# Causal attention with a gated token-shift feed-forward block, four batches

A Trainium2 kernel in raw Bass, and a series of changes to it. Each change is traced through the code, then its result is given.

For each of four batches the kernel normalises `x`, runs causal attention in four groups of four heads, adds the result to `x`, normalises again and applies a gated squared-ReLU mix. A first score pass finds row maxima on VectorE. A second pass folds the negated maxima into the matmul, ScalarE writes the exponentials to `probs`, and TensorE sums them with `va` into `acc`. `rounds` pipelines this as one opening phase, a loop of three trips with four phases each, three final phases and a tail per engine. Semaphore counts alone order the engines: the PSUM bank `shared` passes from use to use by `bank_full` and `bank_read`, and the stores of `y` are counted on `out_done`.

## The inputs

The reference program's inputs, by name, type and shape:

~~~text
L0_attn_x: float32 [4, 1024, 128]
L0_attn_W_qkv: float32 [16, 128, 24]
L0_attn_W_out: float32 [16, 8, 128]
L0_ffn_W_r: float32 [128, 128]
L0_ffn_W_k: float32 [128, 128]
L0_ffn_W_v: float32 [128, 128]
L0_ffn_mu_r: float32 [128]
L0_ffn_mu_k: float32 [128]
~~~

## The kernel

This version passes the check below.

~~~python
import concourse.bass as bass
import concourse.mybir as mybir
from contextlib import ExitStack
F32 = mybir.dt.float32
BF16 = mybir.dt.bfloat16
ALU = mybir.AluOpType
ACT = mybir.ActivationFunctionType
AX = mybir.AxisListType
B, S, D, N, H = 4, 1024, 128, 16, 8
T = S // 128
GH = 4
GROUPS = N // GH
HALF = S // 2
PARTS = 3
QK_ROWS = 96
ALL_ROWS = QK_ROWS + PARTS
VW = 32
CHUNKS = 36
AHEAD = 12
LAG = 3
RING = 3
PSLOTS = 12
SCALE = H ** -0.5
EPS = 1e-5
LOW = -1e30
QK_DMAS = 2 * PARTS * PARTS
def _pass2():
    chunks = []
    for half in range(2):
        base, t0 = half * HALF, half * 4
        for i in range(t0):
            chunks += [[(h, i, base, 512, 0)] for h in range(GH)]
        chunks += [[(h, t0, base, 512, 0)] for h in range(GH)]
        chunks += [[(h, t0 + 1, base + 128, 384, 0), (h, t0 + 3, base + 384, 128, 384)] for h in range(GH)]
        chunks += [[(h, t0 + 2, base + 256, 256, 256 * (h % 2)) for h in (p, p + 1)] for p in (0, 2)]
    return chunks
PASS2 = _pass2()
SET_ENDS = [3, 7, 9, 13, 17, 21, 25, 29, 33, 35]
SETS = len(SET_ENDS)
HALF_SETS = 3
DIAGONAL = {c: 0 for c in (0, 1, 2, 3, 26, 27, 28, 29)}
DIAGONAL |= {c: 3 for c in (4, 5, 6, 7, 30, 31, 32, 33)}
DIAGONAL |= {c: 2 for c in (8, 9, 34, 35)}
MASKS = len(DIAGONAL)
def masks_until(c):
    return sum(x <= c for x in DIAGONAL)
def set_of(c):
    return next(k for k, e in enumerate(SET_ENDS) if e >= c)
def pieces_of_set(k):
    first = SET_ENDS[k - 1] + 1 if k else 0
    found = {}
    for c in range(first, SET_ENDS[k] + 1):
        for h, i, q0, n, at in PASS2[c]:
            found.setdefault((i, q0, n), []).append((h, c, at))
    return [(i, q0, n, hs) for (i, q0, n), hs in found.items()]
def _pass1():
    chunks = [[(h, j, 0, 512, 0, None)] for j in range(4, 8) for h in range(GH)]
    chunks += [[(h, 3, 0, 512, 0, 384)] for h in range(GH)]
    chunks += [[(h, 7, 512, 512, 0, 384)] for h in range(GH)]
    for t0 in (0, 4):
        k0 = 128 * t0
        chunks += [[(h, t0, k0, 128, 0, 0), (h, t0 + 2, k0, 384, 128, 384)] for h in range(GH)]
    for t0 in (0, 4):
        k0 = 128 * t0
        chunks += [[(h, t0 + 1, k0, 256, 256 * (h % 2), 256 * (h % 2) + 128) for h in (p, p + 1)] for p in (0, 2)]
    return chunks
PASS1 = _pass1()
OT_LAST, OT_FIRST, MAX_ROW = ("out, 2nd half of the group before", 5), ("out, 1st half", 15), ("max", 26)
PROJECT = [("xT0", 17), ("xT1", 19), ("qk0", 21), ("qk1", 23), ("qk2", 28), ("qk3", 30), ("v0", 32), ("v1", 34)]
MIX = [("xT0", 20), ("xT1", 22), ("r0", 27), ("r1", 28), ("k0", 29), ("k1", 30), ("v0", 32), ("v1", 33), ("y0", 34), ("y1", 35)]
SETUP_USES = ["w_out", "w_t", "xT0", "xT1", "qk0", "qk1", "qk2", "qk3", "v0", "v1", "max"]
def uses_of(off, project, mix, first=False, last=False):
    uses = [] if first else [OT_LAST]
    uses += [OT_FIRST] + ([] if last else [MAX_ROW]) + (PROJECT if project else []) + (MIX if mix else [])
    uses.sort(key=lambda u: u[1])
    return {name: (n, step) for n, (name, step) in enumerate(uses)}
FIRST_USES = len(SETUP_USES) + 2
ROUND_USES = 11 + 3 + 3 + 13
USES_BEFORE = {0: -2, 1: 0, 2: 11, 3: 14, 4: 17}
class Phase:
    def __init__(self, i, off, project=False, mix=False, first=False, last=False, eng=None, products=None):
        self.i, self.off, self.project, self.mix = i, off, project, mix
        self.eng, self.products = eng, products
        self.first, self.last = first, last
        self.final = isinstance(i, int) and i == LAST_ROUND
        self.slot = off % GROUPS
        self.uses = uses_of(off, project, mix, first, last)
        self.steps = {step: name for name, (_, step) in self.uses.items()}
        self.before = {1: 0, 2: 3, 3: 6}[off] if self.final else USES_BEFORE[off]
    def per_round(self, each, more):
        if isinstance(self.i, int):
            return self.i * each + more
        if each not in self.products:
            self.products[each] = self.eng.snap(self.i * each)
        return self.products[each] + more
    def count(self, per_group, more):
        return self.per_round(GROUPS * per_group, self.off * per_group + more)
    def fills(self, ahead):
        return self.per_round(16 * QK_DMAS, 16 * QK_DMAS * ((self.off + ahead) // GROUPS + 1))
    def use(self, name):
        return self.per_round(ROUND_USES, FIRST_USES + self.before + self.uses[name][0])
    def first_pass(self, step):
        n = step + AHEAD
        ahead, r = 1 + n // CHUNKS, n % CHUNKS
        if self.last or (self.final and self.off + ahead >= GROUPS):
            return None
        return ahead, (self.off + ahead) % GROUPS, r
LAST_ROUND = B - 1
def build(nc, x, w_qkv, w_out, w_r, w_k, w_v, mu_r, mu_k, out):
    nc.disable_value_cache = True
    ctx = ExitStack()
    with ctx:
        def sb(name, shape, dt=F32):
            return ctx.enter_context(nc.sbuf_tensor(name, shape, dt))
        def ps(name):
            return ctx.enter_context(nc.psum_tensor(name, [128, 512], F32))
        def sem(name):
            return ctx.enter_context(nc.semaphore(name))
        qa = sb("qa", [128, GROUPS, GH, S], BF16)
        ka = sb("ka", [128, GROUPS, GH, S], BF16)
        va = sb("va", [128, GROUPS, T, GH, VW])
        probs = sb("probs", [128, PSLOTS, 512])
        q_parts = sb("q_parts", [128, PARTS, S], BF16)
        k_parts = sb("k_parts", [128, PARTS, S], BF16)
        v_all = sb("v_all", [128, T, D])
        x_ln = sb("x_ln", [128, T, D])
        x1 = sb("x1", [128, T, D])
        att = sb("att", [128, T, D])
        xn = sb("xn", [128, T, D])
        xT = sb("xT", [128, 1 + S])
        scaled = sb("scaled", [128, S])
        xr = sb("xr", [128, S])
        xk = sb("xk", [128, S])
        gate = sb("gate", [128, S])
        k_relu = sb("k_relu", [128, S])
        k_act = sb("k_act", [128, S])
        yT = sb("yT", [128, S])
        y = sb("y", [128, T, D])
        rest = sb("rest", [128, 2, 512])
        oT = sb("oT", [128, 512])
        inv = sb("inv", [128, 4, GH])
        inv_w = sb("inv_w", [128, 4, GH])
        part_max = sb("part_max", [128, GH, T, 3])
        far_max = sb("far_max", [128, GH, 4])
        q_max = sb("q_max", [128, GH * T])
        neg_rest = sb("neg_rest", [GH * T, 128])
        neg_parts = sb("neg_parts", [GH * T, PARTS, 128], BF16)
        stats = sb("stats", [128, T, 6])
        mean_var = sb("mean_var", [128, T, 2])
        var_eps = sb("var_eps", [128, T])
        rstd = sb("rstd", [128, T])
        shift = sb("shift", [128, T])
        minus_half = sb("minus_half", [128, T])
        w_all = sb("w_all", [128, N, 3 * H])
        wq = sb("wq", [128, D])
        wk = sb("wk", [128, D])
        wv = sb("wv", [128, D])
        wo = sb("wo", [128, D])
        w_sum = sb("w_sum", [128, D])
        w_mix = sb("w_mix", [128, 3, D])
        w_mixT = sb("w_mixT", [128, 3, D])
        mu = sb("mu", [128, 2])
        one_less_mu = sb("one_less_mu", [128, 2])
        ident = sb("ident", [128, 128])
        ident_bf = sb("ident_bf", [128, 128], BF16)
        causal = sb("causal", [128, 128], BF16)
        ones = sb("ones", [128, 128])
        bank2 = [ps(f"scores2_{n}") for n in range(RING)]
        bank1 = [ps(f"scores1_{n}") for n in range(RING)]
        acc = ps("acc")
        shared = ps("shared")
        x_in = sem("x_in")
        w_in = sem("w_in")
        x1_in = sem("x1_in")
        qk_in = [sem(f"qk_in{n}") for n in range(GROUPS)]
        rows_in = sem("rows_in")
        out_done = sem("out_done")
        pool_setup = sem("pool_setup")
        consts_ready = sem("consts_ready")
        zeroed = sem("zeroed")
        w_ready = sem("w_ready")
        bn_done = sem("bn_done")
        stats_ready = sem("stats_ready")
        norm_step = sem("norm_step")
        xn_ready = sem("xn_ready")
        bank_full = sem("bank_full")
        bank_read = sem("bank_read")
        hi_ready = sem("hi_ready")
        mid_ready = sem("mid_ready")
        lo_ready = sem("lo_ready")
        v_ready = sem("v_ready")
        s1_full = sem("s1_full")
        s1_read = sem("s1_read")
        far_done = sem("far_done")
        max_ready = sem("max_ready")
        split_step = sem("split_step")
        parts_ready = sem("parts_ready")
        s2_full = sem("s2_full")
        exp_done = sem("exp_done")
        masked = sem("masked")
        sets_done = sem("sets_done")
        acc_read = sem("acc_read")
        inv_step = sem("inv_step")
        att_ready = sem("att_ready")
        scaled_r = sem("scaled_r")
        mixed = sem("mixed")
        gate_ready = sem("gate_ready")
        act_ready = sem("act_ready")
        y_ready = sem("y_ready")
        values_cleared = sem("values_cleared")
        pool_passed = sem("pool_passed")
        dve_passed = sem("dve_passed")
        block = ctx.enter_context(nc.Block())
        def wait_apart(eng, sem, value):
            eng.wait_ge(sem, value)
            if not isinstance(value, int):
                eng.sem_inc(pool_passed if eng is nc.gpsimd else dve_passed, 1)
        def rounds(eng, phase):
            phase(Phase(0, 0, first=True))
            with eng.Fori(0, B - 1) as i:
                multiples = {}
                phase(Phase(i, 1, project=True, eng=eng, products=multiples))
                phase(Phase(i, 2, eng=eng, products=multiples))
                phase(Phase(i, 3, eng=eng, products=multiples))
                phase(Phase(i, 4, mix=True, eng=eng, products=multiples))
            for off in (1, 2, 3):
                phase(Phase(LAST_ROUND, off, last=off == 3))
        last_use = LAST_ROUND * ROUND_USES + FIRST_USES + 3 + 3 + 2
        TAIL_USES = {name: last_use + n for n, name in enumerate([OT_LAST[0]] + [m for m, _ in MIX])}
        SETUP = {name: n for n, name in enumerate(SETUP_USES)}
        @block.sync
        def _(sp):
            def load_qk(slot):
                rows = slice(32 * slot, 32 * slot + 32)
                for i in range(PARTS):
                    for j in range(PARTS):
                        at = (PARTS * i + j) * H
                        sp.dma_start(qa[at:at + H, slot, :, :], q_parts[rows, i, :]).then_inc(qk_in[slot], 16)
                        sp.dma_start(ka[at:at + H, slot, :, :], k_parts[rows, j, :]).then_inc(qk_in[slot], 16)
            def load_rows(slot):
                for a in range(PARTS):
                    dst = qa[QK_ROWS + a:QK_ROWS + a + 1, slot, :, :].rearrange("a h (j s) -> a (h j) s", s=128)
                    sp.dma_start(dst, neg_parts[:, a, :]).then_inc(rows_in, 16)
            sp.sem_inc(out_done, 16)
            sp.dma_start(x_ln[:, :, :], x[0].rearrange("(p h) d -> p h d", h=T)).then_inc(x_in, 16)
            sp.dma_start(w_all[:, :, :], w_qkv.rearrange("n d e -> d n e")).then_inc(w_in, 16)
            sp.dma_start(wo[:, :], w_out.rearrange("n h d -> (n h) d")).then_inc(w_in, 16)
            for n, w in enumerate((w_r, w_k, w_v)):
                sp.dma_start(w_mix[:, n, :], w[:, :]).then_inc(w_in, 16)
            for n, m in enumerate((mu_r, mu_k)):
                sp.dma_start(mu[:, n:n + 1], m.rearrange("(d o) -> d o", o=1)).then_inc(w_in, 16)
            sp.wait_ge(zeroed, 3)
            sp.wait_ge(lo_ready, 4)
            load_qk(0)
            load_qk(1)
            sp.wait_ge(parts_ready, 1)
            load_rows(0)
            def phase(f):
                if f.project:
                    sp.wait_ge(xn_ready, f.per_round(2, 1))
                    nxt = x[bass.ds(f.i + 1, 1)]
                    sp.dma_start(x_ln[:, :, :], nxt.rearrange("b (p h) d -> p (b h) d", h=T)).then_inc(x_in, 16)
                if not (f.final and f.off >= 2):
                    slot = (f.off + 2) % GROUPS
                    if not f.first:
                        if f.off >= 2:
                            sp.wait_ge(s2_full, f.count(CHUNKS, -CHUNKS))
                        sp.wait_ge(lo_ready, f.per_round(4, 8 if f.off in (2, 3, 4) else 4))
                    load_qk(slot)
                if f.off == 3:
                    if f.final:
                        sp.wait_ge(y_ready, 2 * LAST_ROUND)
                        src = x[LAST_ROUND:LAST_ROUND + 1]
                    else:
                        src = x[bass.ds(f.i, 1)]
                    sp.dma_start(x1[:, :, :], src.rearrange("b (p h) d -> p (b h) d", h=T)).then_inc(x1_in, 16)
                if MAX_ROW[0] in f.uses:
                    sp.wait_ge(parts_ready, f.count(1, 2))
                    load_rows((f.off + 1) % GROUPS)
                if f.mix:
                    sp.wait_ge(y_ready, f.per_round(2, 2))
                    dst = out[bass.ds(f.i, 1)].rearrange("b (p h) d -> p (b h) d", h=T)
                    sp.dma_start(dst, y[:, :, :]).then_inc(out_done, 16)
            rounds(sp, phase)
            dst = out[LAST_ROUND].rearrange("(p h) d -> p h d", h=T)
            for u in range(2):
                sp.wait_ge(y_ready, 2 * LAST_ROUND + u + 1)
                sp.dma_start(dst[:, 4 * u:4 * u + 4, :], y[:, 4 * u:4 * u + 4, :]).then_inc(out_done, 16)
            sp.wait_ge(out_done, 16 * (B + 2))
        @block.gpsimd
        def _(pool):
            g = nc.gpsimd
            g.memset(ident[:, :], 0.0).then_inc(pool_setup, 1)
            g.memset(ident_bf[:, :], 0.0).then_inc(pool_setup, 1)
            g.memset(causal[:, :], 0.0).then_inc(pool_setup, 1)
            g.memset(minus_half[:, :], -0.5).then_inc(pool_setup, 1)
            g.memset(ones[:, :], 1.0).then_inc(consts_ready, 1)
            wait_apart(pool, pool_setup, 4)
            for m in (ident, ident_bf):
                g.affine_select(out=m[:, :], in_=m[:, :], compare_op=ALU.not_equal, fill=1.0, base=0,
                                pattern=[[-1, 128]], channel_multiplier=1).then_inc(consts_ready, 1)
            g.affine_select(out=causal[:, :], in_=causal[:, :], compare_op=ALU.is_ge, fill=LOW, base=0,
                            pattern=[[-1, 128]], channel_multiplier=1).then_inc(consts_ready, 1)
            def normalise(src, ln):
                wait_apart(pool, stats_ready, ln + 1)
                g.tensor_tensor(rstd[:, :], var_eps[:, :], minus_half[:, :], ALU.pow).then_inc(norm_step, 1)
                wait_apart(pool, norm_step, ln * 3 + 1)
                g.tensor_tensor(shift[:, :], mean_var[:, :, 0], rstd[:, :], ALU.mult).then_inc(norm_step, 1)
                wait_apart(pool, norm_step, ln * 3 + 2)
                g.tensor_scalar(shift[:, :], shift[:, :], -1.0, 1.0, ALU.mult, ALU.mult).then_inc(norm_step, 1)
                wait_apart(pool, norm_step, ln * 3 + 3)
                for h in range(T):
                    last = g.tensor_scalar(xn[:, h, :], src[:, h, :], rstd[:, h:h + 1], shift[:, h:h + 1],
                                           ALU.mult, ALU.add)
                last.then_inc(xn_ready, 1)
            def third_part(side, half, n):
                dst = (q_parts, k_parts)[side]
                cols = slice(HALF * half, HALF * half + HALF)
                wait_apart(pool, mid_ready, n + 1)
                g.tensor_tensor(dst[:, 2, cols], rest[:, half, :], dst[:, 1, cols], ALU.subtract).then_inc(lo_ready, 1)
            def place_values(slot):
                src = v_all[:, :, 32 * slot:32 * slot + 32].rearrange("p t (n h) -> p t n h", h=H)
                g.tensor_copy(va[:, slot, :, :, 0:H], src).then_inc(v_ready, 1)
            normalise(x_ln, 0)
            for n in range(4):
                third_part(n // 2, n % 2, n)
            wait_apart(pool, values_cleared, 1)
            wait_apart(pool, bank_read, SETUP["v1"] + 1)
            place_values(0)
            place_values(1)
            def scale_x(done):
                for side in range(2):
                    if side:
                        wait_apart(pool, mixed, done + 1)
                    g.tensor_scalar(scaled[:, :], xT[:, 1:1 + S], mu[:, side:side + 1], 1.0,
                                    ALU.mult, ALU.mult).then_inc(scaled_r, 1)
            def square_k(half, use):
                cols = slice(HALF * half, HALF * half + HALF)
                wait_apart(pool, bank_read, use + 1)
                g.tensor_tensor(k_act[:, cols], k_relu[:, cols], k_relu[:, cols], ALU.mult).then_inc(act_ready, 1)
            def phase(f):
                if not (f.final and f.off >= 2):
                    if f.off >= 2:
                        wait_apart(pool, sets_done, f.count(SETS, -SETS))
                    place_values((f.off + 2) % GROUPS)
                for step in range(CHUNKS):
                    if step in DIAGONAL:
                        wait_apart(pool, exp_done, f.count(CHUNKS, step + 1))
                        blocks = probs[:, step % PSLOTS, :].rearrange("p (a c) -> p a c", c=128)
                        blocks = blocks[:, 0:4:DIAGONAL[step], :] if DIAGONAL[step] else blocks[:, 0:1, :]
                        g.affine_select(out=blocks, in_=blocks, compare_op=ALU.is_ge, fill=0.0, base=0,
                                        pattern=[[0, blocks.shape[1]], [1, 128]],
                                        channel_multiplier=-1).then_inc(masked, 1)
                    name = f.steps.get(step)
                    if f.project:
                        if step == 9:
                            normalise(x_ln, f.per_round(2, 1))
                        if name and name.startswith("qk"):
                            n = int(name[2])
                            third_part(n // 2, n % 2, f.per_round(4, 4 + n))
                    if f.mix:
                        if step == 13:
                            normalise(x1, f.per_round(2, 2))
                        if name == "xT1":
                            wait_apart(pool, bank_read, f.use("xT1") + 1)
                            scale_x(f.per_round(2, 0))
                        if name in ("k0", "k1"):
                            square_k(int(name[1]), f.use(name))
            rounds(pool, phase)
            normalise(x1, 2 * LAST_ROUND + 1)
            wait_apart(pool, bank_read, TAIL_USES["xT1"] + 1)
            scale_x(2 * LAST_ROUND)
            for half in range(2):
                square_k(half, TAIL_USES[f"k{half}"])
        @block.scalar
        def _(act):
            def copy_out(dst, src, use):
                act.wait_ge(bank_full, use + 1)
                nc.scalar.activation(dst, src, ACT.Copy).then_inc(bank_read, 1)
            def transposed_x(u, use):
                dst = xT[:, 1:1 + S].rearrange("d (p h) -> d h p", h=T)[:, 4 * u:4 * u + 4, :]
                copy_out(dst, shared[:, :].rearrange("d (h p) -> d h p", h=4), use)
            def two_parts(n, use):
                dst = (q_parts, k_parts)[n // 2]
                cols = slice(HALF * (n % 2), HALF * (n % 2) + HALF)
                act.wait_ge(bank_full, use + 1)
                nc.scalar.activation(dst[:, 0, cols], shared[:, :], ACT.Copy).then_inc(hi_ready, 1)
                act.wait_ge(bank_read, use + 1)
                nc.scalar.activation(dst[:, 1, cols], rest[:, n % 2, :], ACT.Copy).then_inc(mid_ready, 1)
            def tanh_gate(half, use):
                cols = slice(HALF * half, HALF * half + HALF)
                act.wait_ge(bank_full, use + 1)
                nc.scalar.activation(gate[:, cols], shared[:, :], ACT.Tanh, scale=0.5).then_inc(bank_read, 1)
            def relu_k(half, use):
                cols = slice(HALF * half, HALF * half + HALF)
                act.wait_ge(bank_full, use + 1)
                nc.scalar.activation(k_relu[:, cols], shared[:, :], ACT.Relu).then_inc(bank_read, 1)
            copy_out(w_sum[:, :], shared[:, 0:D], SETUP["w_out"])
            copy_out(w_mixT[:, :, :].rearrange("p a b -> p (a b)"), shared[:, 0:3 * D], SETUP["w_t"])
            act.wait_ge(w_ready, 7)
            for u in range(2):
                transposed_x(u, SETUP[f"xT{u}"])
            for n in range(4):
                two_parts(n, SETUP[f"qk{n}"])
            for u in range(2):
                copy_out(v_all[:, 4 * u:4 * u + 4, :].rearrange("p a b -> p (a b)"), shared[:, :], SETUP[f"v{u}"])
            def read_acc(f, sets):
                act.wait_ge(sets_done, sets)
                nc.scalar.activation(oT[:, :], acc[:, :], ACT.Copy).then_inc(acc_read, 1)
            def phase(f):
                for step in range(CHUNKS):
                    act.wait_ge(s2_full, f.count(CHUNKS, step + 1))
                    if step >= PSLOTS:
                        act.wait_ge(sets_done, f.count(SETS, set_of(step - PSLOTS) + 1))
                    elif not f.first:
                        act.wait_ge(sets_done, f.count(SETS, set_of(step - PSLOTS + CHUNKS) + 1 - SETS))
                    nc.scalar.activation(probs[:, step % PSLOTS, :], bank2[step % RING][:, :], ACT.Exp,
                                         scale=SCALE).then_inc(exp_done, 1)
                    if step == 2 and not f.first:
                        read_acc(f, f.count(SETS, 0))
                    if step == SET_ENDS[HALF_SETS - 1] + LAG:
                        if not f.first:
                            act.wait_ge(bank_full, f.use(OT_LAST[0]) + 1)
                        read_acc(f, f.count(SETS, HALF_SETS))
                    name = f.steps.get(step)
                    if name in ("xT0", "xT1"):
                        transposed_x(int(name[2]), f.use(name))
                    elif f.project and name and name.startswith("qk"):
                        n = int(name[2])
                        if n == 0:
                            act.wait_ge(qk_in[(f.off + 2) % GROUPS], f.fills(2))
                        two_parts(n, f.use(name))
                    elif f.project and name in ("v0", "v1"):
                        u = int(name[1])
                        if u == 0:
                            act.wait_ge(v_ready, f.count(1, 3))
                        copy_out(v_all[:, 4 * u:4 * u + 4, :].rearrange("p a b -> p (a b)"), shared[:, :], f.use(name))
                    elif name in ("r0", "r1"):
                        tanh_gate(int(name[1]), f.use(name))
                    elif name in ("k0", "k1"):
                        relu_k(int(name[1]), f.use(name))
            rounds(act, phase)
            read_acc(None, SETS * B * GROUPS)
            for u in range(2):
                transposed_x(u, TAIL_USES[f"xT{u}"])
            for half in range(2):
                tanh_gate(half, TAIL_USES[f"r{half}"])
            for half in range(2):
                relu_k(half, TAIL_USES[f"k{half}"])
        @block.vector
        def _(dve):
            v = nc.vector
            def reduce_chunk(r, bank, done, first_ever):
                piece = PASS1[r][0]
                h, j = piece[0], piece[1]
                src = bank[:, :]
                if r < 16:
                    dst = far_max[:, h, j - 4:j - 3]
                elif r < 24:
                    dst = part_max[:, h, j, 0:1]
                elif r < 32:
                    dst = part_max[:, h, :, :].rearrange("p t c -> p (t c)")[:, 3 * j + 2:3 * j + 6]
                    src = src.rearrange("p (a c) -> p a c", c=128)
                else:
                    dst = part_max[:, h:h + 2, j + 1, 0]
                    src = src.rearrange("p (a c) -> p a c", c=256)
                dve.wait_ge(s1_full, done + 1)
                v.reduce_max(dst, src, AX.X).then_inc(s1_read, 1)
            def finish_max(groups, chunks):
                dve.wait_ge(s1_read, chunks)
                v.reduce_max(q_max[:, :].rearrange("p (g b a) -> p g a b", b=2, a=2),
                             part_max[:, :, :, :].rearrange("p h (c a b) k -> p (h c) a b k", a=2, b=2),
                             AX.X).then_inc(far_done, 1)
                dve.wait_ge(far_done, groups + 1)
                far = q_max[:, :].rearrange("p (h t) -> p h t", t=T)[:, :, 4:8]
                v.tensor_tensor(far, far, far_max[:, :, :], ALU.max).then_inc(max_ready, 1)
                dve.wait_ge(max_ready, groups + 1)
            def split_max(use, rows, steps):
                got = shared[0:GH * T, 0:128]
                dve.wait_ge(bank_full, use + 1)
                if rows is not None:
                    dve.wait_ge(rows_in, rows)
                v.tensor_scalar(neg_parts[:, 0, :], got, -1.0, None, ALU.mult).then_inc(split_step, 1)
                dve.wait_ge(split_step, steps + 1)
                v.scalar_tensor_tensor(neg_rest[:, :], got, -1.0, neg_parts[:, 0, :], ALU.mult,
                                       ALU.subtract).then_inc(bank_read, 1)
                dve.wait_ge(bank_read, use + 1)
                v.tensor_copy(neg_parts[:, 1, :], neg_rest[:, :]).then_inc(split_step, 1)
                dve.wait_ge(split_step, steps + 2)
                v.tensor_tensor(neg_parts[:, 2, :], neg_rest[:, :], neg_parts[:, 1, :], ALU.subtract).then_inc(parts_ready, 1)
            def bn(src, tiles):
                for h in tiles:
                    v.bn_stats(stats[:, h, :], src[:, h, :]).then_inc(bn_done, 1)
            def bn_end(ln):
                wait_apart(dve, bn_done, ln * (2 * T) + T)
                for h in range(T):
                    v.bn_aggr(mean_var[:, h, :], stats[:, h, :]).then_inc(bn_done, 1)
                wait_apart(dve, bn_done, ln * (2 * T) + 2 * T)
                v.tensor_scalar(var_eps[:, :], mean_var[:, :, 1], EPS, None, ALU.add).then_inc(stats_ready, 1)
            def rest_of(n, use):
                cols = slice(HALF * (n % 2), HALF * (n % 2) + HALF)
                dst = (q_parts, k_parts)[n // 2]
                v.tensor_tensor(rest[:, n % 2, :], shared[:, :], dst[:, 0, cols], ALU.subtract).then_inc(bank_read, 1)
            def normalise_out(slot, half, use, units):
                got = shared[:, :].rearrange("p (j n c) -> p j n c", j=4, n=GH)
                dve.wait_ge(bank_full, use + 1)
                v.reciprocal(inv[:, :, :], got[:, :, :, H]).then_inc(inv_step, 1)
                dve.wait_ge(inv_step, units * 2 + 1)
                w = w_sum[:, :].rearrange("p (n j) -> p j n", j=T)[:, 4 * half:4 * half + 4, GH * slot:GH * slot + GH]
                v.tensor_tensor(inv_w[:, :, :], inv[:, :, :], w, ALU.mult).then_inc(inv_step, 1)
                dve.wait_ge(inv_step, units * 2 + 2)
                dst = att[:, :, :].rearrange("p h (n j) -> p j n h", j=T)[:, 4 * half:4 * half + 4, GH * slot:GH * slot + GH, :]
                v.tensor_tensor(dst, got[:, :, :, 0:H], inv_w[:, :, :].unsqueeze(3).broadcast_to([128, 4, GH, H]),
                                ALU.mult).then_inc(bank_read, 1)
            def add_attention(batches, use):
                dve.wait_ge(x1_in, batches * 16 + 16)
                dve.wait_ge(bank_read, use + 1)
                v.tensor_tensor(x1[:, :, :], att[:, :, :], x1[:, :, :], ALU.add).then_inc(att_ready, 1)
                dve.wait_ge(att_ready, batches + 1)
            def mix_x(side, n):
                dve.wait_ge(scaled_r, n + 1)
                v.scalar_tensor_tensor((xr, xk)[side][:, :], xT[:, 0:S], one_less_mu[:, side:side + 1],
                                       scaled[:, :], ALU.mult, ALU.add).then_inc(mixed, 1)
            def gate_end(batches, use):
                dve.wait_ge(bank_read, use + 1)
                v.tensor_scalar(gate[:, :], gate[:, :], 0.5, 0.5, ALU.mult, ALU.add).then_inc(gate_ready, 1)
                dve.wait_ge(gate_ready, batches + 1)
            def gate_v(half, use):
                cols = slice(HALF * half, HALF * half + HALF)
                dve.wait_ge(bank_full, use + 1)
                v.tensor_tensor(yT[:, cols], shared[:, :], gate[:, cols], ALU.mult).then_inc(bank_read, 1)
            def add_y(u, use, stored):
                dve.wait_ge(bank_full, use + 1)
                if u == 0:
                    dve.wait_ge(out_done, stored)
                v.tensor_tensor(y[:, 4 * u:4 * u + 4, :], shared[:, :].rearrange("p (h d) -> p h d", h=4),
                                x1[:, 4 * u:4 * u + 4, :], ALU.add).then_inc(bank_read, 1)
            v.memset(va[:, :, :, :, :], 0.0).then_inc(w_ready, 1)
            v.memset(part_max[:, :, :, :], 3 * LOW).then_inc(w_ready, 1)
            v.memset(xT[:, 0:1], 0.0).then_inc(w_ready, 1)
            dve.wait_ge(w_ready, 1)
            v.memset(va[:, :, :, :, H:H + 1], 1.0).then_inc(values_cleared, 1)
            dve.wait_ge(x_in, 16)
            bn(x_ln, range(T))
            bn_end(0)
            dve.wait_ge(w_in, 7 * 16)
            qkv = w_all[:, :, :].rearrange("p (g n) e -> p g e n", n=GH)
            v.tensor_copy(wq[:, :].rearrange("p (g e n) -> p g e n", e=H, n=GH), qkv[:, :, 0:H, :]).then_inc(w_ready, 1)
            v.tensor_copy(wk[:, :].rearrange("p (g e n) -> p g e n", e=H, n=GH), qkv[:, :, H:2 * H, :]).then_inc(w_ready, 1)
            v.tensor_copy(wv[:, :].rearrange("p (n h) -> p n h", h=H), w_all[:, :, 2 * H:3 * H]).then_inc(w_ready, 1)
            v.tensor_scalar(one_less_mu[:, :], mu[:, :], -1.0, 1.0, ALU.mult, ALU.add).then_inc(w_ready, 1)
            v.memset(qa[64:96, :, :, :].bitcast(F32), 0.0).then_inc(zeroed, 1)
            v.memset(ka[64:96, :, :, :].bitcast(F32), 0.0).then_inc(zeroed, 1)
            v.memset(ka[96:96 + PARTS, :, :, :], 1.0).then_inc(zeroed, 1)
            for n in range(4):
                dve.wait_ge(hi_ready, n + 1)
                if n >= 2:
                    dve.wait_ge(lo_ready, n - 1)
                rest_of(n, SETUP[f"qk{n}"])
            for n in range(CHUNKS + AHEAD):
                reduce_chunk(n % CHUNKS, bank1[n % RING], n, True)
                if n == CHUNKS - 1:
                    finish_max(0, CHUNKS)
                if n == CHUNKS + 2:
                    split_max(SETUP["max"], None, 0)
            def phase(f):
                for step in range(CHUNKS):
                    ahead = f.first_pass(step)
                    if ahead:
                        groups, slot, r = ahead
                        reduce_chunk(r, bank1[r % RING], f.count(CHUNKS, groups * CHUNKS + r), False)
                        if r == CHUNKS - 1:
                            finish_max(f.count(1, groups), f.count(CHUNKS, (groups + 1) * CHUNKS))
                    name = f.steps.get(step)
                    if name == OT_LAST[0]:
                        normalise_out((f.off - 1) % GROUPS, 1, f.use(name), f.count(2, -1))
                    elif name == OT_FIRST[0]:
                        normalise_out(f.slot, 0, f.use(name), f.count(2, 0))
                    elif name == MAX_ROW[0]:
                        split_max(f.use(name), f.count(48, 48), f.count(2, 2))
                    elif f.project and name and name.startswith("qk"):
                        n = int(name[2])
                        dve.wait_ge(hi_ready, f.per_round(4, 4 + n + 1))
                        dve.wait_ge(lo_ready, f.per_round(4, 4 + n - 1))
                        rest_of(n, f.use(name))
                    elif f.mix and name in ("v0", "v1"):
                        gate_v(int(name[1]), f.use(name))
                    elif f.mix and name in ("y0", "y1"):
                        add_y(int(name[1]), f.use(name), f.per_round(16, 16))
                        v_done(f.use(name) + 1)
                    if f.project and 4 <= step < 8:
                        if step == 4:
                            dve.wait_ge(x_in, f.per_round(16, 32))
                        bn(x_ln, (2 * (step - 4), 2 * (step - 4) + 1))
                        if step == 7:
                            bn_end(f.per_round(2, 1))
                    if f.mix:
                        if step == 7:
                            add_attention(f.per_round(1, 0), f.use(OT_LAST[0]))
                        if 8 <= step < 12:
                            bn(x1, (2 * (step - 8), 2 * (step - 8) + 1))
                        if step == 11:
                            bn_end(f.per_round(2, 2))
                        if name == "xT1" or step == 24:
                            side = int(step == 24)
                            mix_x(side, f.per_round(2, side))
                        if name == "k1":
                            gate_end(f.per_round(1, 0), f.use("r1"))
            def v_done(use):
                dve.wait_ge(bank_read, use)
                dve.sem_inc(y_ready, 1)
            rounds(dve, phase)
            normalise_out(GROUPS - 1, 1, TAIL_USES[OT_LAST[0]], 2 * B * GROUPS - 1)
            add_attention(LAST_ROUND, TAIL_USES[OT_LAST[0]])
            bn(x1, range(T))
            bn_end(2 * LAST_ROUND + 1)
            for side in range(2):
                mix_x(side, 2 * LAST_ROUND + side)
            gate_end(LAST_ROUND, TAIL_USES["r1"])
            for half in range(2):
                gate_v(half, TAIL_USES[f"v{half}"])
            for u in range(2):
                add_y(u, TAIL_USES[f"y{u}"], 16 * B)
                v_done(TAIL_USES[f"y{u}"] + 1)
        @block.tensor
        def _(pe):
            mm = nc.tensor.matmul
            def take_bank(use):
                pe.wait_ge(bank_read, use)
            def first_pass(slot, r, bank, done):
                if not (isinstance(done, int) and done < RING):
                    pe.wait_ge(s1_read, done + (1 - RING))
                for h, j, k0, n, at, diag in PASS1[r]:
                    last = mm(bank[:, at:at + n], qa[0:QK_ROWS, slot, h, 128 * j:128 * j + 128],
                              ka[0:QK_ROWS, slot, h, k0:k0 + n], start=True, stop=diag is None)
                    if diag is not None:
                        last = mm(bank[:, diag:diag + 128], ident_bf[:, :], causal[:, :], start=False, stop=True)
                last.then_inc(s1_full, 1)
            def second_pass(slot, c, bank):
                for h, i, q0, n, at in PASS2[c]:
                    last = mm(bank[:, at:at + n], ka[0:ALL_ROWS, slot, h, 128 * i:128 * i + 128],
                              qa[0:ALL_ROWS, slot, h, q0:q0 + n], start=True, stop=True)
                last.then_inc(s2_full, 1)
            def values(slot, k):
                pieces = pieces_of_set(k)
                for i, q0, n, heads in pieces:
                    at = q0 % HALF
                    for h, c, place in heads:
                        last = mm(acc[VW * h:VW * h + VW, at:at + n], va[:, slot, i, h, :],
                                  probs[:, c % PSLOTS, place:place + n], start=i == 0,
                                  stop=k in (HALF_SETS - 1, SETS - 1))
                last.then_inc(sets_done, 1)
            def transpose_out(use):
                take_bank(use)
                for j in range(4):
                    last = nc.tensor.transpose(shared[:, 128 * j:128 * j + 128], oT[:, 128 * j:128 * j + 128], ident[:, :])
                last.then_inc(bank_full, 1)
            def transpose_max(use):
                take_bank(use)
                nc.tensor.transpose(shared[0:GH * T, 0:128], q_max[:, :], ident[:, :]).then_inc(bank_full, 1)
            def transpose_x(u, use):
                take_bank(use)
                for h in range(4):
                    last = nc.tensor.transpose(shared[:, 128 * h:128 * h + 128], xn[:, 4 * u + h, :], ident[:, :])
                last.then_inc(bank_full, 1)
            def project_qk(n, use):
                take_bank(use)
                half = n % 2
                mm(shared[:, :], (wq, wk)[n // 2][:, :], xT[:, 1 + HALF * half:1 + HALF * half + HALF],
                   start=True, stop=True).then_inc(bank_full, 1)
            def project_v(u, use):
                take_bank(use)
                for t in range(4):
                    at = 1 + 128 * (4 * u + t)
                    last = mm(shared[:, 128 * t:128 * t + 128], xT[:, at:at + 128], wv[:, :], start=True, stop=True)
                last.then_inc(bank_full, 1)
            def mix_product(n, src, half, use):
                take_bank(use)
                mm(shared[:, :], w_mixT[:, n, :], src[:, HALF * half:HALF * half + HALF],
                   start=True, stop=True).then_inc(bank_full, 1)
            def transpose_y(u, use):
                take_bank(use)
                tiles = yT[:, :].rearrange("d (p h) -> d h p", h=T)
                for h in range(4):
                    last = nc.tensor.transpose(shared[:, 128 * h:128 * h + 128], tiles[:, 4 * u + h, :], ident[:, :])
                last.then_inc(bank_full, 1)
            pe.wait_ge(consts_ready, 4)
            pe.wait_ge(w_in, 7 * 16)
            mm(shared[:, 0:D], ones[:, :], wo[:, :], start=True, stop=True).then_inc(bank_full, 1)
            take_bank(SETUP["w_t"])
            for n in range(3):
                last = nc.tensor.transpose(shared[:, 128 * n:128 * n + 128], w_mix[:, n, :], ident[:, :])
            last.then_inc(bank_full, 1)
            pe.wait_ge(xn_ready, 1)
            for u in range(2):
                transpose_x(u, SETUP[f"xT{u}"])
            pe.wait_ge(w_ready, 7)
            for n in range(4):
                project_qk(n, SETUP[f"qk{n}"])
            for u in range(2):
                project_v(u, SETUP[f"v{u}"])
            for n in range(CHUNKS + AHEAD):
                if n % CHUNKS == 0:
                    pe.wait_ge(qk_in[n // CHUNKS], 16 * QK_DMAS)
                first_pass(n // CHUNKS, n % CHUNKS, bank1[n % RING], n)
                if n == CHUNKS + 2:
                    pe.wait_ge(max_ready, 1)
                    transpose_max(SETUP["max"])
            def phase(f):
                for step in range(CHUNKS):
                    if step == 0:
                        pe.wait_ge(rows_in, f.count(48, 48))
                    if step >= RING or not f.first:
                        pe.wait_ge(exp_done, f.count(CHUNKS, step + 1 - RING))
                    second_pass(f.slot, step, bank2[step % RING])
                    ahead = f.first_pass(step)
                    if ahead:
                        groups, slot, r = ahead
                        if r == 0:
                            pe.wait_ge(qk_in[slot], f.fills(groups))
                        first_pass(slot, r, bank1[r % RING], f.count(CHUNKS, groups * CHUNKS + r))
                    if step - LAG in SET_ENDS:
                        k = SET_ENDS.index(step - LAG)
                        end = SET_ENDS[k]
                        pe.wait_ge(exp_done, f.count(CHUNKS, end + 1))
                        if end in DIAGONAL:
                            pe.wait_ge(masked, f.count(MASKS, masks_until(end)))
                        if k == 0:
                            pe.wait_ge(v_ready, f.count(1, 1))
                        if k in (0, HALF_SETS) and not (f.first and k == 0):
                            pe.wait_ge(acc_read, f.count(2, int(k > 0)))
                        values(f.slot, k)
                    elif step - LAG + CHUNKS in SET_ENDS and not f.first:
                        k = SET_ENDS.index(step - LAG + CHUNKS)
                        end = SET_ENDS[k]
                        pe.wait_ge(exp_done, f.count(CHUNKS, end + 1 - CHUNKS))
                        pe.wait_ge(masked, f.count(MASKS, masks_until(end) - MASKS))
                        values((f.off - 1) % GROUPS, k)
                    name = f.steps.get(step)
                    if not name:
                        continue
                    use = f.use(name)
                    if name == OT_LAST[0]:
                        pe.wait_ge(acc_read, f.count(2, 0))
                        transpose_out(use)
                    elif name == OT_FIRST[0]:
                        pe.wait_ge(acc_read, f.count(2, 1))
                        transpose_out(use)
                    elif name == MAX_ROW[0]:
                        pe.wait_ge(max_ready, f.count(1, 2))
                        transpose_max(use)
                    elif name in ("xT0", "xT1"):
                        pe.wait_ge(xn_ready, f.per_round(2, 2 if f.project else 3))
                        transpose_x(int(name[2]), use)
                    elif name.startswith("qk"):
                        project_qk(int(name[2]), use)
                    elif f.project:
                        project_v(int(name[1]), use)
                    elif name in ("r0", "r1"):
                        pe.wait_ge(mixed, f.per_round(2, 1))
                        mix_product(0, xr, int(name[1]), use)
                    elif name in ("k0", "k1"):
                        pe.wait_ge(mixed, f.per_round(2, 2))
                        mix_product(1, xk, int(name[1]), use)
                    elif name in ("v0", "v1"):
                        pe.wait_ge(act_ready, f.per_round(2, int(name[1]) + 1))
                        mix_product(2, k_act, int(name[1]), use)
                    else:
                        transpose_y(int(name[1]), use)
            rounds(pe, phase)
            for k in (SETS - 2, SETS - 1):
                pe.wait_ge(exp_done, CHUNKS * (B * GROUPS - 1) + SET_ENDS[k] + 1)
                pe.wait_ge(masked, MASKS * (B * GROUPS - 1) + masks_until(SET_ENDS[k]))
                values(GROUPS - 1, k)
            pe.wait_ge(acc_read, 2 * B * GROUPS)
            transpose_out(TAIL_USES[OT_LAST[0]])
            pe.wait_ge(xn_ready, 2 * B)
            for u in range(2):
                transpose_x(u, TAIL_USES[f"xT{u}"])
            pe.wait_ge(mixed, 2 * LAST_ROUND + 1)
            for half in range(2):
                mix_product(0, xr, half, TAIL_USES[f"r{half}"])
            pe.wait_ge(mixed, 2 * LAST_ROUND + 2)
            for half in range(2):
                mix_product(1, xk, half, TAIL_USES[f"k{half}"])
            for half in range(2):
                pe.wait_ge(act_ready, 2 * LAST_ROUND + half + 1)
                mix_product(2, k_act, half, TAIL_USES[f"v{half}"])
            for u in range(2):
                transpose_y(u, TAIL_USES[f"y{u}"])
def kernel(**inputs):
    import numpy as np
    import concourse.bacc as bacc
    from concourse.bass_utils import run_bass_kernel_spmd
    names = ["L0_attn_x", "L0_attn_W_qkv", "L0_attn_W_out", "L0_ffn_W_r", "L0_ffn_W_k", "L0_ffn_W_v",
             "L0_ffn_mu_r", "L0_ffn_mu_k"]
    nc = bacc.Bacc("TRN2", target_bir_lowering=False, num_devices=1)
    arrays, args = {}, []
    for name in names:
        a = np.ascontiguousarray(inputs[name])
        arrays[f"in_{name}"] = a
        args.append(nc.dram_tensor(f"in_{name}", a.shape, mybir.dt.from_np(a.dtype), kind="ExternalInput").ap())
    args.append(nc.dram_tensor("out_x", (B, S, D), F32, kind="ExternalOutput").ap())
    build(nc, *args)
    r = run_bass_kernel_spmd(nc, [arrays], core_ids=[0])
    return r.results[0]["out_x"]
~~~

## The check

Each version is built for the chip and then run in the instruction-level simulator with its race detector on. The run must end, and the outputs must be finite and agree with the reference within bounds. A version can fail by a data race (a PSUM bank conflict among them), a semaphore race, a deadlock, NaN or inf, wrong values, a read of memory that it has not written, or a refusal by the build. The simulator fills memory that was never written with NaN and refuses most reads of bytes that still belong to an earlier tile.

## Change 1, to the kernel above

~~~diff
--- before.py
+++ after.py
@@ -286,7 +286,7 @@
             for u in range(2):
                 sp.wait_ge(y_ready, 2 * LAST_ROUND + u + 1)
                 sp.dma_start(dst[:, 4 * u:4 * u + 4, :], y[:, 4 * u:4 * u + 4, :]).then_inc(out_done, 16)
-            sp.wait_ge(out_done, 16 * (B + 2))
+            sp.wait_ge(out_done, 16 * (B + 1))
         @block.gpsimd
         def _(pool):
             g = nc.gpsimd
~~~

The change lowers the last wait of the sync engine on `out_done` from `16 * (B + 2)` to `16 * (B + 1)`. Two things are to be checked: whether that wait covers every increment of `out_done`, both closing stores of `y` included, and whether the waits on `out_done` in `add_y` still agree with the opening `sp.sem_inc(out_done, 16)`.

Before the tail, `out_done` holds 16 from `sp.sem_inc(out_done, 16)` and 16 from each of the three stores in the loop `eng.Fori(0, B - 1)`, which makes 64. The tail loop then issues two stores, each with `.then_inc(out_done, 16)`, and between them the sync engine waits only on `y_ready`. One landed store gives 80 and both give 96. The sixteen steps of each store come from DMA engines that finish independently. The new wait asks for 80, so it passes with 16 steps outstanding, and nothing decides which store filled the count.

In `add_y` the loop awaits `f.per_round(16, 16)`, which is the opening 16 plus 16 for each of the i earlier stores. The tail awaits `16 * B` = 64, the opening 16 plus three stores. No further store is issued until `y_ready` rises after `add_y`, so these waits hold.

The closing wait alone breaks: it is a race on `out_done`, and the sync engine can end while part of `out[LAST_ROUND]` is unwritten.

Verdict: it fails with a semaphore race.

Result: the version failed with a semaphore race.

~~~text
SemaphoreRace: SP (I-9614) waits for semaphore $108 out_done >= 80, which can be met by SP (I-328) (incremented it to 80) and also by SP (I-330) (incremented it to 96): on hardware the wait may pass after either.
~~~

## Change 2, to the kernel above

~~~diff
--- before.py
+++ after.py
@@ -286,7 +286,7 @@
             for u in range(2):
                 sp.wait_ge(y_ready, 2 * LAST_ROUND + u + 1)
                 sp.dma_start(dst[:, 4 * u:4 * u + 4, :], y[:, 4 * u:4 * u + 4, :]).then_inc(out_done, 16)
-            sp.wait_ge(out_done, 16 * (B + 2))
+            sp.wait_ge(out_done, 16 * (B + 1))
         @block.gpsimd
         def _(pool):
             g = nc.gpsimd
@@ -371,7 +371,7 @@
             wait_apart(pool, bank_read, TAIL_USES["xT1"] + 1)
             scale_x(2 * LAST_ROUND)
             for half in range(2):
-                square_k(half, TAIL_USES[f"k{half}"])
+                square_k(half, 2 * LAST_ROUND + half)
         @block.scalar
         def _(act):
             def copy_out(dst, src, use):
~~~

The change lowers the closing wait on `out_done` to `16 * (B + 1)` and passes `2 * LAST_ROUND + half` to the tail's `square_k` calls, which wait on `bank_read`. Two things are to be checked: whether the closing wait covers both last stores of `y`, and whether each tail `square_k` reads its half of `k_relu` only after `relu_k` has written it.

`out_done` receives 16 from `sp.sem_inc(out_done, 16)`, 48 from three loop stores and 32 from the two tail stores, 96 in all. The closing wait for 80 passes with 16 outstanding, which is a fault. It is the sync engine's last instruction, however, behind `sp.wait_ge(y_ready, 2 * LAST_ROUND + u + 1)`, which needs the tail's whole feed-forward chain.

In that chain `square_k` waits for `use + 1` on `bank_read`, now 7 and 8. The setup's `qk2` and `qk3` already reached those counts, and Pool has just waited for `TAIL_USES["xT1"] + 1` = 114. The tail's `relu_k(0)` waits for `bank_full` 117 and itself raises `bank_read` to 117. It is ordered behind Pool's second write of `scaled`, through `mix_x`, `mixed` and `mix_product`, but `square_k(0)` stands after that write.

Pool therefore reads `k_relu` as round 2 left it, and no line orders that read against the write in `relu_k`. This data race is met before the closing wait.

Verdict: it fails with a data race.

Result: the version failed with a data race.

~~~text
RaceCondition: Single-core race (core 0)
WRITE(k_relu) without proper synchronization with prior op READ(k_relu) which is Pool instruction #468, but this WRITE is only synchronized with Pool instructions through #467.
Prior Instruction I-1297 :  PL TensorTensor wait:S[bank_read]>=7 out=[dt.float32@k_act_set:[[1024, 128], [1, 512]]] in=[dt.float32@k_relu_set:[[1024, 128], [1, 512]], dt.float32@k_relu_set:[[1024, 128], [1, 512]]] op=AluOpType.mult  update:S[act_ready]++1
Current Instruction I-3556 : ACT Activation wait:S[bank_full]>=117 out=[dt.float32@k_relu_set:[[1024, 128], [1, 512]]] in=[dt.float32@shared_set:[[512, 128], [1, 512]], 0, 1, 0] func=ActivationFunctionType.Relu  update:S[bank_read]++1
~~~

## Change 3, to the kernel above

~~~diff
--- before.py
+++ after.py
@@ -286,7 +286,7 @@
             for u in range(2):
                 sp.wait_ge(y_ready, 2 * LAST_ROUND + u + 1)
                 sp.dma_start(dst[:, 4 * u:4 * u + 4, :], y[:, 4 * u:4 * u + 4, :]).then_inc(out_done, 16)
-            sp.wait_ge(out_done, 16 * (B + 2))
+            sp.wait_ge(out_done, 16 * (B + 1))
         @block.gpsimd
         def _(pool):
             g = nc.gpsimd
@@ -586,7 +586,7 @@
                     elif f.mix and name in ("v0", "v1"):
                         gate_v(int(name[1]), f.use(name))
                     elif f.mix and name in ("y0", "y1"):
-                        add_y(int(name[1]), f.use(name), f.per_round(16, 16))
+                        add_y(int(name[1]), f.use(name), f.per_round(16, 0))
                         v_done(f.use(name) + 1)
                     if f.project and 4 <= step < 8:
                         if step == 4:
@@ -620,7 +620,7 @@
             for half in range(2):
                 gate_v(half, TAIL_USES[f"v{half}"])
             for u in range(2):
-                add_y(u, TAIL_USES[f"y{u}"], 16 * B)
+                add_y(u, TAIL_USES[f"y{u}"], 16 * LAST_ROUND)
                 v_done(TAIL_USES[f"y{u}"] + 1)
         @block.tensor
         def _(pe):
~~~

The change lowers by 16 the `out_done` values awaited at the end and in `add_y`, and keeps `sp.sem_inc(out_done, 16)`. Two things are to be checked: whether `add_y` writes `y` only after the previous batch's store has read it, and whether the closing wait is met only after both last stores have landed.

In round i `add_y` now awaits 16·i, while `sp.sem_inc(out_done, 16)` supplies 16 itself, so round 1's wait is met with no store landed. Another line orders `y`. The sync engine issues the `x1` load at `off` 3, behind the previous round's store, and VectorE waits for it in full with `dve.wait_ge(x1_in, batches * 16 + 16)`, ahead of both `add_y` calls in the loop and in the tail. Both transfers span 128 partitions, so each uses all 16 engines of one queue. The Trainium skill, page "DMA: Bandwidth & Descriptors", states that when a later descriptor of an engine's queue completes, an earlier one has finished reading. The store has read `y` before `add_y` writes it.

At the end `out_done` holds 16 + 48 = 64 before the tail, then 80 after one tail store and 96 after both. No wait on `out_done` separates the two stores. The closing wait for 80 is met while one store's 16 are outstanding, from either store's steps, so it is a race on the semaphore.

Verdict: it fails with a semaphore race.

Result: the version failed with a semaphore race.

~~~text
SemaphoreRace: SP (I-9612) waits for semaphore $108 out_done >= 80, which can be met by SP (I-328) (incremented it to 80) and also by SP (I-330) (incremented it to 96): on hardware the wait may pass after either.
~~~

## Change 4, to the kernel above

~~~diff
--- before.py
+++ after.py
@@ -135,7 +135,7 @@
         k_relu = sb("k_relu", [128, S])
         k_act = sb("k_act", [128, S])
         yT = sb("yT", [128, S])
-        y = sb("y", [128, T, D])
+        y = att
         rest = sb("rest", [128, 2, 512])
         oT = sb("oT", [128, 512])
         inv = sb("inv", [128, 4, GH])
@@ -204,7 +204,9 @@
         att_ready = sem("att_ready")
         scaled_r = sem("scaled_r")
         mixed = sem("mixed")
+        gate_tanh = sem("gate_tanh")
         gate_ready = sem("gate_ready")
+        relu_ready = sem("relu_ready")
         act_ready = sem("act_ready")
         y_ready = sem("y_ready")
         values_cleared = sem("values_cleared")
@@ -241,7 +243,6 @@
                 for a in range(PARTS):
                     dst = qa[QK_ROWS + a:QK_ROWS + a + 1, slot, :, :].rearrange("a h (j s) -> a (h j) s", s=128)
                     sp.dma_start(dst, neg_parts[:, a, :]).then_inc(rows_in, 16)
-            sp.sem_inc(out_done, 16)
             sp.dma_start(x_ln[:, :, :], x[0].rearrange("(p h) d -> p h d", h=T)).then_inc(x_in, 16)
             sp.dma_start(w_all[:, :, :], w_qkv.rearrange("n d e -> d n e")).then_inc(w_in, 16)
             sp.dma_start(wo[:, :], w_out.rearrange("n h d -> (n h) d")).then_inc(w_in, 16)
@@ -286,7 +287,7 @@
             for u in range(2):
                 sp.wait_ge(y_ready, 2 * LAST_ROUND + u + 1)
                 sp.dma_start(dst[:, 4 * u:4 * u + 4, :], y[:, 4 * u:4 * u + 4, :]).then_inc(out_done, 16)
-            sp.wait_ge(out_done, 16 * (B + 2))
+            sp.wait_ge(out_done, 16 * (B + 1))
         @block.gpsimd
         def _(pool):
             g = nc.gpsimd
@@ -334,9 +335,9 @@
                         wait_apart(pool, mixed, done + 1)
                     g.tensor_scalar(scaled[:, :], xT[:, 1:1 + S], mu[:, side:side + 1], 1.0,
                                     ALU.mult, ALU.mult).then_inc(scaled_r, 1)
-            def square_k(half, use):
+            def square_k(half, n):
                 cols = slice(HALF * half, HALF * half + HALF)
-                wait_apart(pool, bank_read, use + 1)
+                wait_apart(pool, relu_ready, n + 1)
                 g.tensor_tensor(k_act[:, cols], k_relu[:, cols], k_relu[:, cols], ALU.mult).then_inc(act_ready, 1)
             def phase(f):
                 if not (f.final and f.off >= 2):
@@ -357,6 +358,8 @@
                             normalise(x_ln, f.per_round(2, 1))
                         if name and name.startswith("qk"):
                             n = int(name[2])
+                            if n == 0:
+                                wait_apart(pool, qk_in[(f.off + 2) % GROUPS], f.fills(2))
                             third_part(n // 2, n % 2, f.per_round(4, 4 + n))
                     if f.mix:
                         if step == 13:
@@ -365,13 +368,13 @@
                             wait_apart(pool, bank_read, f.use("xT1") + 1)
                             scale_x(f.per_round(2, 0))
                         if name in ("k0", "k1"):
-                            square_k(int(name[1]), f.use(name))
+                            square_k(int(name[1]), f.per_round(2, int(name[1])))
             rounds(pool, phase)
             normalise(x1, 2 * LAST_ROUND + 1)
             wait_apart(pool, bank_read, TAIL_USES["xT1"] + 1)
             scale_x(2 * LAST_ROUND)
             for half in range(2):
-                square_k(half, TAIL_USES[f"k{half}"])
+                square_k(half, 2 * LAST_ROUND + half)
         @block.scalar
         def _(act):
             def copy_out(dst, src, use):
@@ -380,7 +383,7 @@
             def transposed_x(u, use):
                 dst = xT[:, 1:1 + S].rearrange("d (p h) -> d h p", h=T)[:, 4 * u:4 * u + 4, :]
                 copy_out(dst, shared[:, :].rearrange("d (h p) -> d h p", h=4), use)
-            def two_parts(n, use):
+            def two_parts(n, use, before):
                 dst = (q_parts, k_parts)[n // 2]
                 cols = slice(HALF * (n % 2), HALF * (n % 2) + HALF)
                 act.wait_ge(bank_full, use + 1)
@@ -401,7 +404,7 @@
             for u in range(2):
                 transposed_x(u, SETUP[f"xT{u}"])
             for n in range(4):
-                two_parts(n, SETUP[f"qk{n}"])
+                two_parts(n, SETUP[f"qk{n}"], n)
             for u in range(2):
                 copy_out(v_all[:, 4 * u:4 * u + 4, :].rearrange("p a b -> p (a b)"), shared[:, :], SETUP[f"v{u}"])
             def read_acc(f, sets):
@@ -427,9 +430,7 @@
                         transposed_x(int(name[2]), f.use(name))
                     elif f.project and name and name.startswith("qk"):
                         n = int(name[2])
-                        if n == 0:
-                            act.wait_ge(qk_in[(f.off + 2) % GROUPS], f.fills(2))
-                        two_parts(n, f.use(name))
+                        two_parts(n, f.use(name), None)
                     elif f.project and name in ("v0", "v1"):
                         u = int(name[1])
                         if u == 0:
@@ -474,7 +475,6 @@
                 dve.wait_ge(far_done, groups + 1)
                 far = q_max[:, :].rearrange("p (h t) -> p h t", t=T)[:, :, 4:8]
                 v.tensor_tensor(far, far, far_max[:, :, :], ALU.max).then_inc(max_ready, 1)
-                dve.wait_ge(max_ready, groups + 1)
             def split_max(use, rows, steps):
                 got = shared[0:GH * T, 0:128]
                 dve.wait_ge(bank_full, use + 1)
@@ -529,10 +529,8 @@
                 cols = slice(HALF * half, HALF * half + HALF)
                 dve.wait_ge(bank_full, use + 1)
                 v.tensor_tensor(yT[:, cols], shared[:, :], gate[:, cols], ALU.mult).then_inc(bank_read, 1)
-            def add_y(u, use, stored):
+            def add_y(u, use):
                 dve.wait_ge(bank_full, use + 1)
-                if u == 0:
-                    dve.wait_ge(out_done, stored)
                 v.tensor_tensor(y[:, 4 * u:4 * u + 4, :], shared[:, :].rearrange("p (h d) -> p h d", h=4),
                                 x1[:, 4 * u:4 * u + 4, :], ALU.add).then_inc(bank_read, 1)
             v.memset(va[:, :, :, :, :], 0.0).then_inc(w_ready, 1)
@@ -586,7 +584,7 @@
                     elif f.mix and name in ("v0", "v1"):
                         gate_v(int(name[1]), f.use(name))
                     elif f.mix and name in ("y0", "y1"):
-                        add_y(int(name[1]), f.use(name), f.per_round(16, 16))
+                        add_y(int(name[1]), f.use(name))
                         v_done(f.use(name) + 1)
                     if f.project and 4 <= step < 8:
                         if step == 4:
@@ -620,7 +618,7 @@
             for half in range(2):
                 gate_v(half, TAIL_USES[f"v{half}"])
             for u in range(2):
-                add_y(u, TAIL_USES[f"y{u}"], 16 * B)
+                add_y(u, TAIL_USES[f"y{u}"])
                 v_done(TAIL_USES[f"y{u}"] + 1)
         @block.tensor
         def _(pe):
~~~

The change makes `y` an alias of `att`, drops the `out_done` waits in `add_y`, makes `square_k` wait on a new `relu_ready`, and moves or removes other waits. Two things are to be checked: whether `relu_ready` reaches each value that `square_k` awaits, and whether `two_parts` overwrites `q_parts` and `k_parts` only after the DMAs of `load_qk` have read them.

`relu_k` still ends in `.then_inc(bank_read, 1)`, so `relu_ready` stays 0 while `square_k` awaits 1 or more: that wait never passes. In the `off` 1 phase `two_parts` writes `q_parts` at step 21 without a wait on `qk_in`, so the reads of `load_qk(3)` are not ordered before it. Both faults, like the sharing `y = att`, lie in `rounds`.

The setup comes first. `finish_max` ends with `v.tensor_tensor(far, far, far_max[:, :, :], ALU.max)`, which reads all of `far_max`, and the diff deletes `dve.wait_ge(max_ready, groups + 1)` behind it. The setup loop calls it at n = 35. At n = 36 `reduce_chunk` has r = 0, h = 0, j = 4 and writes `far_max[:, 0, 0:1]`. It waits for `s1_full` 37, whose matmul waits for `s1_read` 34; neither depends on `max_ready`.

That write is unordered with the read of `far_max` before it: a data race. TensorE's chunk 39 needs `s1_read` 37 from this reduction, so TensorE enters `rounds` only after it, and the faults there wait on TensorE.

Verdict: it fails with a data race.

Result: the version failed with a data race.

~~~text
RaceCondition: Single-core race (core 0)
WRITE(far_max) without proper synchronization with prior op READ(far_max) which is DVE instruction #70, but this WRITE is only synchronized with DVE instructions through #69.
Prior Instruction I-3679 : DVE TensorTensor wait:S[far_done]>=1 out=[dt.float32@q_max_set+4:[[32, 128], [8, 4], [1, 4]]] in=[dt.float32@q_max_set+4:[[32, 128], [8, 4], [1, 4]], dt.float32@far_max_set:[[16, 128], [1, 16]]] op=AluOpType.max  update:S[max_ready]++1
Current Instruction I-3681 : DVE TensorReduce wait:S[s1_full]>=37 out=[dt.float32@far_max_set:[[16, 128], [1, 1]]] in=[dt.float32@scores1_0_set:[[512, 128], [1, 512]]] op=AluOpType.max axis=AxisListType.X  update:S[s1_read]++1
~~~

## Change 5, to the kernel above

~~~diff
--- before.py
+++ after.py
@@ -241,7 +241,6 @@
                 for a in range(PARTS):
                     dst = qa[QK_ROWS + a:QK_ROWS + a + 1, slot, :, :].rearrange("a h (j s) -> a (h j) s", s=128)
                     sp.dma_start(dst, neg_parts[:, a, :]).then_inc(rows_in, 16)
-            sp.sem_inc(out_done, 16)
             sp.dma_start(x_ln[:, :, :], x[0].rearrange("(p h) d -> p h d", h=T)).then_inc(x_in, 16)
             sp.dma_start(w_all[:, :, :], w_qkv.rearrange("n d e -> d n e")).then_inc(w_in, 16)
             sp.dma_start(wo[:, :], w_out.rearrange("n h d -> (n h) d")).then_inc(w_in, 16)
@@ -286,7 +285,7 @@
             for u in range(2):
                 sp.wait_ge(y_ready, 2 * LAST_ROUND + u + 1)
                 sp.dma_start(dst[:, 4 * u:4 * u + 4, :], y[:, 4 * u:4 * u + 4, :]).then_inc(out_done, 16)
-            sp.wait_ge(out_done, 16 * (B + 2))
+            sp.wait_ge(out_done, 16 * (B + 1))
         @block.gpsimd
         def _(pool):
             g = nc.gpsimd
@@ -529,10 +528,8 @@
                 cols = slice(HALF * half, HALF * half + HALF)
                 dve.wait_ge(bank_full, use + 1)
                 v.tensor_tensor(yT[:, cols], shared[:, :], gate[:, cols], ALU.mult).then_inc(bank_read, 1)
-            def add_y(u, use, stored):
+            def add_y(u, use):
                 dve.wait_ge(bank_full, use + 1)
-                if u == 0:
-                    dve.wait_ge(out_done, stored)
                 v.tensor_tensor(y[:, 4 * u:4 * u + 4, :], shared[:, :].rearrange("p (h d) -> p h d", h=4),
                                 x1[:, 4 * u:4 * u + 4, :], ALU.add).then_inc(bank_read, 1)
             v.memset(va[:, :, :, :, :], 0.0).then_inc(w_ready, 1)
@@ -586,7 +583,7 @@
                     elif f.mix and name in ("v0", "v1"):
                         gate_v(int(name[1]), f.use(name))
                     elif f.mix and name in ("y0", "y1"):
-                        add_y(int(name[1]), f.use(name), f.per_round(16, 16))
+                        add_y(int(name[1]), f.use(name))
                         v_done(f.use(name) + 1)
                     if f.project and 4 <= step < 8:
                         if step == 4:
@@ -620,7 +617,7 @@
             for half in range(2):
                 gate_v(half, TAIL_USES[f"v{half}"])
             for u in range(2):
-                add_y(u, TAIL_USES[f"y{u}"], 16 * B)
+                add_y(u, TAIL_USES[f"y{u}"])
                 v_done(TAIL_USES[f"y{u}"] + 1)
         @block.tensor
         def _(pe):
~~~

The change removes the opening increment of `out_done` and the wait on it in `add_y`, and lowers the closing wait to `16 * (B + 1)`. Two things are to be checked: whether each store of `y` has finished reading before the next batch's `add_y` overwrites it, and whether the closing wait equals the total that the stores add to `out_done`.

Round i's store of `y` is issued by the sync engine at `off` 4. The `x1` load of the next round, at `off` 3, follows it on the same queue. Both have a slowest dimension of 128 on both sides, so each uses all 16 DMA engines. VectorE awaits that load in `add_attention` with `dve.wait_ge(x1_in, batches * 16 + 16)`, the full count of all loads so far. In the loop this stands at step 7, ahead of `add_y` at steps 34 and 35. In the tail it asks for 64 and again precedes `add_y`. The Trainium skill, page "DMA: Bandwidth & Descriptors", states that when a later descriptor in an engine's queue completes, an earlier one has finished reading. Each store has therefore read `y` before the next batch overwrites it.

With the opening increment gone, `out_done` counts stores alone. `eng.Fori(0, B - 1)` makes three trips with one store each, and the tail adds two: 5 × 16 = 80. The closing wait asks for `16 * (B + 1)` = 80, exactly that total, so all five stores have landed.

Verdict: it passes the check.

Result: the version passed the check.

## Change 6, to the kernel above

~~~diff
--- before.py
+++ after.py
@@ -241,7 +241,6 @@
                 for a in range(PARTS):
                     dst = qa[QK_ROWS + a:QK_ROWS + a + 1, slot, :, :].rearrange("a h (j s) -> a (h j) s", s=128)
                     sp.dma_start(dst, neg_parts[:, a, :]).then_inc(rows_in, 16)
-            sp.sem_inc(out_done, 16)
             sp.dma_start(x_ln[:, :, :], x[0].rearrange("(p h) d -> p h d", h=T)).then_inc(x_in, 16)
             sp.dma_start(w_all[:, :, :], w_qkv.rearrange("n d e -> d n e")).then_inc(w_in, 16)
             sp.dma_start(wo[:, :], w_out.rearrange("n h d -> (n h) d")).then_inc(w_in, 16)
@@ -286,7 +285,7 @@
             for u in range(2):
                 sp.wait_ge(y_ready, 2 * LAST_ROUND + u + 1)
                 sp.dma_start(dst[:, 4 * u:4 * u + 4, :], y[:, 4 * u:4 * u + 4, :]).then_inc(out_done, 16)
-            sp.wait_ge(out_done, 16 * (B + 2))
+            sp.wait_ge(out_done, 16 * (B + 1))
         @block.gpsimd
         def _(pool):
             g = nc.gpsimd
@@ -586,7 +585,7 @@
                     elif f.mix and name in ("v0", "v1"):
                         gate_v(int(name[1]), f.use(name))
                     elif f.mix and name in ("y0", "y1"):
-                        add_y(int(name[1]), f.use(name), f.per_round(16, 16))
+                        add_y(int(name[1]), f.use(name), f.per_round(16, 0))
                         v_done(f.use(name) + 1)
                     if f.project and 4 <= step < 8:
                         if step == 4:
@@ -620,7 +619,7 @@
             for half in range(2):
                 gate_v(half, TAIL_USES[f"v{half}"])
             for u in range(2):
-                add_y(u, TAIL_USES[f"y{u}"], 16 * B)
+                add_y(u, TAIL_USES[f"y{u}"], 16 * LAST_ROUND)
                 v_done(TAIL_USES[f"y{u}"] + 1)
         @block.tensor
         def _(pe):
~~~

The change removes the opening increment of `out_done` and lowers by 16 the values awaited on it in `add_y` and at the end. Two things are to be checked: whether each value awaited in `add_y` counts every earlier store that reads `y`, and whether the closing wait equals the total that all stores add to `out_done`.

With the opening increment gone, only stores raise `out_done`, by 16 each. When round i reaches `add_y`, the rounds before it have issued i stores, and `f.per_round(16, 0)` is 16·i. Round 0 awaits 0, and no store has read `y` yet. The round's own store stands behind `sp.wait_ge(y_ready, f.per_round(2, 2))`, a value that `v_done` reaches only after both halves are written, so it cannot fill the count. The tail awaits `16 * LAST_ROUND` = 48, the three loop stores, and its two stores wait for `y_ready` 7 and 8. The wait stands at `u == 0`, ahead of both halves on VectorE. The first tail store reads `y[:, 0:4, :]` while the second `add_y` writes `y[:, 4:8, :]`, which is disjoint. Every awaited value counts all earlier readers of `y`.

Three loop stores and two tail stores add 5 × 16 = 80 in total. The closing wait asks for `16 * (B + 1)` = 80. No smaller set of stores reaches that value, so it is met only when every store has landed.

Verdict: it passes the check.

Result: the version passed the check.

## Change 7, on top of change 5

~~~diff
--- before.py
+++ after.py
@@ -135,7 +135,7 @@
         k_relu = sb("k_relu", [128, S])
         k_act = sb("k_act", [128, S])
         yT = sb("yT", [128, S])
-        y = sb("y", [128, T, D])
+        y = att
         rest = sb("rest", [128, 2, 512])
         oT = sb("oT", [128, 512])
         inv = sb("inv", [128, 4, GH])
~~~

The change drops the separate buffer for `y` and makes `y` another name for `att`. Two things are to be checked: whether everything `normalise_out` writes to `att` stays intact until the `add_attention` that reads it, and whether each store of `y` has finished reading before `normalise_out` writes those bytes again.

In the `off` 4 phase `f.slot` is 0, and at step 15 `normalise_out` writes heads 0 to 3 of batch i + 1 into `att`. Steps 34 and 35 then run `add_y`, which writes all of `y`, now the same bytes. The next batch's `add_attention` would read overwritten columns. VectorE makes both writes, ordered through `bank_read` and `bank_full`, so this fault shows only when outputs are compared after the run.

Round i's store is issued at the end of `off` 4. In rounds 1 and 2, VectorE waits at step 4 of `off` 1 on `x_in`, for an `x_ln` load queued behind the previous round's store on the same 16 engines, before `normalise_out` writes at step 5. The final phases have `project=False`: no such load or wait. After round 2's store, step 5 of the final `off` 1 phase writes `att`. The rows awaited at step 0 were loaded ahead of the store, `qk_in[3]` is awaited at step 24, and the `x1` load comes at `off` 3.

Nothing orders that write after the store's read of `att`: a data race, raised during the run.

Verdict: it fails with a data race.

Result: the version failed with a data race.

~~~text
RaceCondition: Single-core race (core 0)
WRITE(att) without proper synchronization with prior op READ(att) that updates out_done to 48, but this WRITE only waited on out_done >= 32. The prior op is SDMA packets on HWDGE queue of SP (qSPDynamicHW) engines 0,1,2,3,4,5,6,7,8,9,10,11,12,13,14,15 (#328 on engine 0).
Prior Instruction I-294 :  SP DMACopy out=[dt.float32@out_x_set:R[SP_tmp_292][[1024, 128], [1, 1024]], R64[SP_bcreg1_lo:SP_bcreg1_hi]] in=[dt.float32@att_set:[[1024, 128], [1, 1024]], R64[SP_bcreg1_lo:SP_bcreg1_hi]] queue=qSPDynamicHW mode=Copy oob_is_err=True cce_op=AluOpType.bypass single_packet=False ant_dge_precooked=True  update:S[out_done]+=16
[cut]
~~~

## Change 8, on top of change 6

~~~diff
--- before.py
+++ after.py
@@ -370,7 +370,7 @@
             wait_apart(pool, bank_read, TAIL_USES["xT1"] + 1)
             scale_x(2 * LAST_ROUND)
             for half in range(2):
-                square_k(half, TAIL_USES[f"k{half}"])
+                square_k(half, 2 * LAST_ROUND + half)
         @block.scalar
         def _(act):
             def copy_out(dst, src, use):
~~~

The change passes `2 * LAST_ROUND + half` instead of `TAIL_USES[f"k{half}"]` to the tail's `square_k` calls, which wait on `bank_read`. Two things are to be checked: whether each tail `square_k` reads its half of `k_relu` only after `relu_k` has written it, and whether it writes `k_act` only after the previous batch's `mix_product` has read it.

`square_k` waits for `use + 1` on `bank_read`, and the tail's calls now ask for 7 and 8. The setup's uses `qk2` and `qk3` already bring `bank_read` to those counts. The tail's `relu_k(0)` serves use 116: it waits for `bank_full` 117 and raises `bank_read` to 117. Its matmul waits for `mixed` 8, which `mix_x` raises after Pool's second write of `scaled`. `relu_k(0)` is thus ordered behind `scale_x`, but `square_k(0)` stands after `scale_x` on Pool, and its wait holds nothing back. It reads `k_relu` as round 2 left it, and no line orders that read against the write in `relu_k(0)`.

For `k_act`, the last earlier reader is round 2's `mix_product` for `v1`, use 100, released at `bank_read` 101. Pool has waited for `TAIL_USES["xT1"] + 1` = 114, and `take_bank` makes the count rise one use at a time, so that read is complete and this place holds.

The first place does not: the read and the write of `k_relu` are a data race, and the squares taken belong to the wrong batch.

Verdict: it fails with a data race.

Result: the version failed with a data race.

~~~text
RaceCondition: Single-core race (core 0)
WRITE(k_relu) without proper synchronization with prior op READ(k_relu) which is Pool instruction #468, but this WRITE is only synchronized with Pool instructions through #467.
Prior Instruction I-1296 :  PL TensorTensor wait:S[bank_read]>=7 out=[dt.float32@k_act_set:[[1024, 128], [1, 512]]] in=[dt.float32@k_relu_set:[[1024, 128], [1, 512]], dt.float32@k_relu_set:[[1024, 128], [1, 512]]] op=AluOpType.mult  update:S[act_ready]++1
Current Instruction I-3555 : ACT Activation wait:S[bank_full]>=117 out=[dt.float32@k_relu_set:[[1024, 128], [1, 512]]] in=[dt.float32@shared_set:[[512, 128], [1, 512]], 0, 1, 0] func=ActivationFunctionType.Relu  update:S[bank_read]++1
~~~
